# A change to a kernel

A Trainium2 kernel in raw Bass. Each change is traced through the code before it is run; then its result is given, and at the end why.

## The inputs

The reference program's inputs, by name, type and shape:

~~~text
x: float32 [16, 128, 512]
ctx_2048: float32 [16, 128, 512]
L0_attn_gamma: float32 [512]
L0_attn_Wq: float32 [512, 2048]
L0_attn_Wkv: float32 [512, 256]
L0_attn_Wo: float32 [2048, 512]
L0_xattn_w_in: float32 [384, 128]
L0_xattn_b_in: float32 [384]
L0_xattn_w_out: float32 [128, 128]
L0_xattn_b_out: float32 [128]
L0_xattn_w_ct: float32 [128, 128]
L0_xattn_b_ct: float32 [128]
L0_ffn_gate_w: float32 [2816, 512]
L0_ffn_down_w: float32 [512, 1408]
L0_ffn_gate_norm_w: float32 [512]
L0_ffn_down_norm_w: float32 [1408]
~~~

## The kernel

This version passes the check below. Parts that the changes do not touch are left out, as marked.

~~~python
import numpy as np
from contextlib import ExitStack
import concourse.bass as bass
from concourse import mybir
F32 = mybir.dt.float32
F32R = mybir.dt.float32r
BF16 = mybir.dt.bfloat16
ALU = mybir.AluOpType
ACT = mybir.ActivationFunctionType
AX = mybir.AxisListType
P = 128
B = 16
D = 512
KD = D // P
# ... lines 15 to 34 left out
    half = t["half"][:, 0:1].to_broadcast([P, B])
# ... lines 36 to 56 left out
            dve.tensor_tensor(t["scale"][:, :], t["r1"][:, :], t["r2"][:, :], ALU.mult).then_inc(dve_done, 1)
            dve.wait_ge(dve_done, 5)
        else:
            dve.tensor_copy(t["scale"][:, :], t["r1"][:, :]).then_inc(dve_done, 1)
            dve.wait_ge(dve_done, 2)
        dve.scalar_tensor_tensor(out=t["shift"][:, :], in0=mean, scalar=-1.0, in1=t["scale"][:, :],
                                 op0=ALU.mult, op1=ALU.mult)
# ... lines 64 to 66 left out
        def sem(name):
            return ctx.enter_context(nc.semaphore(name))
# ... lines 69 to 141 left out
def attention(nc, t):
    STEPS = U * NG
    TK = NG * P
    PAIRS = H // 2
# ... lines 146 to 149 left out
    with ExitStack() as ctx:
        def sb(name, shape, dt):
            return ctx.enter_context(nc.sbuf_tensor(f"a_{name}", shape, dt))
        def sem(name):
            return ctx.enter_context(nc.semaphore(f"a_{name}"))
# ... lines 155 to 178 left out
        rl = sb("rl", [P, 512], F32)
        oN = sb("oN", [P, 2, 512], F32)
        xh_ready = sem("xh_ready")
        q_full, q_free = sem("q_full"), sem("q_free")
# ... lines 183 to 188 left out
        lnl_ready, rl_ready = sem("lnl_ready"), sem("rl_ready")
        oN_ready = sem("oN_ready")
        y_full, x_new = sem("y_full"), sem("x_new")
        block = ctx.enter_context(nc.Block())
        def real(g):
            return not isinstance(g, int) or 0 <= g < G
# ... lines 195 to 235 left out
            def project(out, w_hi, w_lo):
                for k in range(KD):
                    pe.matmul(out, w_hi(k), xTh[:, k, :], start=(k == 0), stop=False)
                    pe.matmul(out, w_hi(k), xTl[:, k, :], start=False, stop=False)
                    mm = pe.matmul(out, w_lo(k), xTh[:, k, :], start=False, stop=(k == KD - 1))
                return mm
# ... lines 242 to 276 left out
            def values(g, par, s):
                cols = slice(s % NG * P, (s % NG + 1) * P)
                pe.wait_ge(pl_ready, done(g, STEPS, s))
                pe.wait_ge(oN_ready, free(g, STEPS, s))
                pe.wait_ge(rl_ready, free(g, STEPS, s))
                pe.matmul(Lb[:, :], t["onesR"][:, :], ph[:, :], start=True, stop=False)
                pe.matmul(Lb[:, :], t["onesR"][:, :], pl[:, :], start=False, stop=True)
                pe.matmul(Ob[:, :], vh[par][:, cols], ph[:, :], start=True, stop=False)
                pe.matmul(Ob[:, :], vh[par][:, cols], pl[:, :], start=False, stop=False)
                pe.matmul(Ob[:, :], vl[par][:, cols], ph[:, :], start=False, stop=True).then_inc(ol_full, 1)
# ... lines 287 to 318 left out
        def _(act):
# ... lines 320 to 322 left out
            def exponentials(g, s):
                act.wait_ge(s_shifted, done(g, STEPS, s, SH0))
                act.wait_ge(ol_full, free(g, STEPS, s))
                act.activation(pr[:, :], Sb[s % 2][:, :], ACT.Exp, scale=DH ** -0.5).then_inc(pr_ready, 1)
                act.wait_ge(pr_ready, done(g, STEPS, s, PR0))
                act.activation(ph[:, :], pr[:, :], ACT.Copy).then_inc(ph_ready, 1)
# ... lines 329 to 337 left out
            def step(g, par, s):
# ... lines 339 to 356 left out
        def _(pool):
# ... lines 358 to 363 left out
            def step(g, par, s):
                pg, ps = before(g, s, 1)
                if real(pg):
                    pool.wait_ge(ph_ready, done(pg, STEPS, ps))
                    pool.tensor_tensor(pl[:, :], pr[:, :], ph[:, :].bitcast(F32), ALU.subtract).then_inc(pl_ready, 1)
                if real(g):
                    pool.wait_ge(negm_ready, done(g, STEPS, s))
                    pool.wait_ge(s_shifted, free(g, STEPS, s))
                    pool.tensor_tensor(
                        Dg[0:32, :].rearrange("p (c i) -> p c i", i=32),
                        t["ident"][0:32, None, 0:32].to_broadcast([32, 16, 32]),
                        negm[:, :, None].to_broadcast([32, 16, 32]), ALU.mult).then_inc(dg_ready, 1)
                if s == STEPS - 2 and real(g + 1):
                    rotated_low(g + 1, 1 - par, 0)
                for pair_g, pair_par, m in pairs_at(g, par, s):
                    rotated_low(pair_g, pair_par, 1 + m)
            groups(pool, step)
        @block.vector
        def _(dve):
# ... lines 383 to 385 left out
            half = P // 2
            def rotate(g, par, r):
                n = KV + r
                width = rot_width(r)
                bank = qbank(par, n)
# ... lines 391 to 408 left out
            def maxima(g, s):
                dve.wait_ge(s_full, done(g, STEPS, s))
                dve.tensor_reduce(rmax[:, :], Sb[s % 2][:, :].rearrange("p (c i) -> p c i", i=32), AX.X, ALU.max,
                                  apply_transpose=True).then_inc(rmax_ready, 1)
                dve.wait_ge(rmax_ready, done(g, STEPS, s))
                for q in range(4):
                    dve.tensor_copy(mparts[:, q, :], rmax[32 * q:32 * q + 32, :]).then_inc(mparts_ready, 1)
                dve.wait_ge(mparts_ready, done(g, 4 * STEPS, 4 * s + 3))
                dve.wait_ge(dg_ready, free(g, STEPS, s))
                dve.tensor_reduce(negm[:, :], mparts[:, :, :].rearrange("p q c -> p c q"), AX.X, ALU.max,
                                  negate=True).then_inc(negm_ready, 1)
            def normalise(g, s):
                dve.wait_ge(rl_ready, done(g, STEPS, s, RL0))
                dve.wait_ge(y_full, free(g, STEPS, s))
                dve.tensor_tensor(oN[:, s % 2, :], Ob[:, :], rl[:, :], ALU.mult).then_inc(oN_ready, 1)
# ... lines 424 to 433 left out
            def step(g, par, s):
# ... lines 435 to 438 left out
                if s == STEPS - 2 and real(g + 1):
                    dve.wait_ge(v_hi, done(g + 1, 1, 0))
                    dve.tensor_tensor(vl[1 - par][:, :], qbank(1 - par, KV)[:, TK:2 * TK], vh[1 - par][:, :].bitcast(F32),
                                      ALU.subtract).then_inc(q_free, 1)
# ... lines 443 to 445 left out
                if s == STEPS - 3 and real(g + 1):
                    for j in range(NG):
                        dve.wait_ge(xT_hi, done(g + 1, NG, j))
                        cols = slice(j * P, (j + 1) * P)
                        dve.tensor_tensor(xTl[:, :, cols], qbank(1 - par, j)[:, :].rearrange("p (k c) -> p k c", k=KD),
                                          xTh[:, :, cols].bitcast(F32), ALU.subtract).then_inc(q_free, 1)
# ... lines 452 to 460 left out
                if s == STEPS - 4 and real(g + 1):
                    for j in range(NG):
                        b = (g + 1) * NG + j
                        row = t["X"][:, bass.ds(b, 1), :].rearrange("p a d -> p (a d)")
                        dve.tensor_scalar(xh[:, j, :], row, t["scale"][:, bass.ds(b, 1)], t["shift"][:, bass.ds(b, 1)],
                                          ALU.mult, ALU.add).then_inc(xh_ready, 1)
            groups(dve, step)
XH = 8
XD = P // XH
BAND = 64
TS = 64
NT = D // TS
PAIRS = XH // 2
WIN = 3 * TS
SLOTS = 8
Q_PARTS = (0, 1, 2, 0, 1, 0)
K_PARTS = (0, 0, 0, 1, 1, 2)
ROWS = len(Q_PARTS) * XD
SHIFTED = ROWS + 3
Q_RUNS = ((0, 0, 3), (3, 0, 2), (5, 0, 1))
K_RUNS = ((0, 0, 1), (1, 0, 1), (2, 0, 2), (4, 1, 2))
# ... lines 482 to 487 stand in the diff
        folded = ctx.enter_context(nc.semaphore("folded"))
        norm_gpsimd, norm_vector = norm_scales(nc, t, False, ctx)
        bv_out = ctx.enter_context(nc.psum_tensor("bv_out", [P, 512], F32))
        block = ctx.enter_context(nc.Block())
        band = ctx.enter_context(nc.sbuf_tensor("band_f32", [P, 3 * 4 * TS], F32))
        band_in = ctx.enter_context(nc.semaphore("band_in"))
        names = ("wqk", "bqk", "wv", "bv", "wout", "bout", "wct", "bct")
        @block.scalar
        def _(act):
            act.dma_start(band[:, :], dram["band"]).then_inc(band_in, 16)
            act.wait_ge(band_in, 16)
            act.activation(t["band"][:, :], band[:, :], ACT.Copy)
# ... lines 500 to 513 stand in the diff
        @block.vector
# ... lines 515 to 522 stand in the diff
def real(b):
    return not isinstance(b, int) or 0 <= b < B
def cross(nc, t, dram):
    with ExitStack() as ctx:
        def sb(name, shape, dt):
            return ctx.enter_context(nc.sbuf_tensor(f"x_{name}", shape, dt))
        def sem(name):
            return ctx.enter_context(nc.semaphore(f"x_{name}"))
        Sm = ctx.enter_context(nc.psum_tensor("Sm", [P, 2, 512], F32))
        Se = ctx.enter_context(nc.psum_tensor("Se", [P, 2, 512], F32))
# ... lines 533 to 588 stand in the diff
                p, hf = divmod(s, 2)
                for j in range(2):
                    first = 4 * hf + 2 * j
                    kind = {0: 0, NT - 2: 2}.get(first, 1)
                    masks = t["band"][:, kind * 4 * TS:(kind + 1) * 4 * TS].rearrange("p (a r c) -> p a r c", a=2, r=2)
                    for hh in range(2):
                        at = S[TS * hh:TS * hh + TS, j, 0:2 * WIN].rearrange("p (a w c) -> p a w c", a=2, w=3)[:, :, 0:3:2, :]
                        pe.matmul(at, t["ident_b"][:, TS * hh:TS * hh + TS], masks, start=True, stop=True, skip_group_check=True)
                for j in range(2):
                    for a in range(2):
                        tile = 4 * hf + 2 * j + a
# ... lines 600 to 729 stand in the diff
                            act.wait_ge(t["gate_sized"], s)
# ... lines 731 to 822 stand in the diff
                half = p // 2
# ... lines 824 to 882 stand in the diff
MAGIC = 1.5 * 2.0 ** 23
def setup_ffn(nc, t, dram):
    with ExitStack() as ctx:
        def sem(name):
            return ctx.enter_context(nc.semaphore(name))
        WIDTHS = (KD * 2 * F, KF * D)
# ... lines 889 to 905 left out
        def _(sp):
            sp.dma_start(w[1][:, :].rearrange("p (k n) -> p k n", k=KF), dram["downT"].rearrange("(k p) n -> p k n", p=P)).then_inc(down_in, 16)
            sp.wait_ge(down_in, 16)
        @block.gpsimd
        def _(pool):
            norm_gpsimd(pool)
            pool.dma_start(t["g1"][:, :], dram["g1"].rearrange("(a n) -> a n", a=1).to_broadcast([P, D])).then_inc(rows_in, 16)
            pool.dma_start(t["g2"][:, :], dram["g2"].rearrange("(a n) -> a n", a=1).to_broadcast([P, F])).then_inc(rows_in, 16)
            pool.wait_ge(rows_in, 32)
        @block.tensor
        def _(pe):
            for i in range(2):
                pe.wait_ge(sized, i + 1)
                pe.matmul(total[:, i:i + 1], t["ones"][:, :], size[:, i:i + 1], start=True, stop=True).then_inc(summed, 1)
        @block.scalar
        def _(act):
            def take_offset(n):
                i, a = PIECES[n]
                act.wait_ge(rounded, n + 1)
                act.activation(q[i][:, a:a + PIECE], w[i][:, a:a + PIECE], ACT.Copy, bias=-MAGIC).then_inc(whole, 1)
# ... lines 926 to 932 left out
        def _(dve):
            def factors(i):
                dve.wait_ge(summed, i + 1)
                dve.tensor_scalar(mean[:, i:i + 1], total[:, i:i + 1], 1.0 / (P * WIDTHS[i]), EPS, ALU.mult, ALU.max).then_inc(chain, 1)
# ... lines 937 to 973 left out
def ffn(nc, t, out):
    H0 = 2
    with ExitStack() as ctx:
        def sb(name, shape, dt):
            return ctx.enter_context(nc.sbuf_tensor(f"f_{name}", shape, dt))
        def sem(name):
            return ctx.enter_context(nc.semaphore(f"f_{name}"))
# ... lines 981 to 1026 left out
        def _(pe):
            def gate_up(b, par, c):
                lo, hi = CHUNKS[c]
                i = (par + c) % 2
                pe.wait_ge(h_ready, free(b, NC, c))
                for bank, at in ((Gb[i], 0), (Ub[i], F)):
                    for k in range(KD):
                        w = k * 2 * F + at
                        mm = pe.matmul(bank[:, 0:hi - lo], xqT[par][:, k * P:(k + 1) * P], t["gateQ"][:, w + lo:w + hi],
                                       start=(k == 0), stop=(k == KD - 1))
                mm.then_inc(gu_full, 1)
            def step(b, par):
# ... lines 1039 to 1042 left out
                if real(b - 1):
# ... lines 1044 to 1046 left out
                    for k in range(KF):
                        mm = pe.transpose(T2[:, k * P:(k + 1) * P], hq[:, k * P:(k + 1) * P], t["ident_b"][:, :])
# ... lines 1049 to 1116 left out
                    pool.tensor_tensor(rms[:, :], hms[:, :], t["half"][:, :], ALU.pow).then_inc(rms_ready, 1)
# ... lines 1118 to 1135 left out
        def _(dve):
            dve.sem_inc(h_ready, H0)
            def row(name, b):
                return t[name][:, bass.ds(b, 1), :].rearrange("p a d -> p (a d)")
# ... lines 1140 to 1142 left out
                dve.tensor_scalar(xn[:, :], row("X", b), t["scale"][:, bass.ds(b, 1)], t["shift"][:, bass.ds(b, 1)],
                                  ALU.mult, ALU.add).then_inc(xn_ready, 1)
# ... lines 1145 to 1167 left out
            def hidden(b, par, c):
                lo, hi = CHUNKS[c]
# ... lines 1170 to 1179 left out
            def hidden_maximum(b, c):
                lo, hi = CHUNKS[c]
# ... lines 1182 to 1208 left out
            def step(b, par):
# ... lines 1210 to 1237 left out
def program(nc, dram, out):
    with ExitStack() as ctx:
        def sb(name, shape, dt):
            return ctx.enter_context(nc.sbuf_tensor(name, shape, dt))
        t = {
            "X": sb("X", [P, B, D], F32),
            "ident": sb("ident", [P, P], F32), "ident_b": sb("ident_b", [P, P], BF16),
            "ones": sb("ones", [P, P], F32), "onesR": sb("onesR", [P, P], F32R),
            "half": sb("half", [P, 1], F32), "Dg": sb("Dg", [P, 512], F32R),
# ... lines 1247 to 1252 left out
        with ExitStack() as own:
            def sa(name, shape, dt):
                t[name] = own.enter_context(nc.sbuf_tensor(name, shape, dt))
# ... lines 1256 to 1269 left out
        t["gate_in"] = gate_stack.enter_context(nc.semaphore("gate_in"))
        t["gate_sized"] = gate_stack.enter_context(nc.semaphore("gate_sized"))
        with ExitStack() as own:
            def sa(name, shape, dt):
                t[name] = own.enter_context(nc.sbuf_tensor(name, shape, dt))
            sa("band", [P, 3 * 4 * TS], BF16)
# ... lines 1276 to 1291 stand in the diff
            def sa(name, shape, dt):
                t[name] = own.enter_context(nc.sbuf_tensor(name, shape, dt))
            sa("gateQ", [P, KD * 2 * F], BF16)
            sa("downQ", [P, KF * D], BF16)
            sa("g1", [P, D], F32)
            sa("g2", [P, F], F32)
# ... lines 1298 to 1300 left out
def constants():
# ... lines 1302 to 1305 left out
    row, col = np.arange(P)[:, None] % TS, np.arange(TS)[None, :]
    below, above = np.where(col >= row, 0.0, -BIG), np.where(col <= row, 0.0, -BIG)
    none = np.full((P, TS), -BIG)
    return {
        "band": np.concatenate([none, above, below, above, below, above, below, above, below, above, below, none], axis=1).astype(np.float32),
        "ident": np.eye(P, dtype=np.float32),
        "cos": np.concatenate([cos, cos]).astype(np.float32),
        "sinS": np.concatenate([sin, -sin]).astype(np.float32),
        "causal": np.where(key > query, -BIG, 0.0).astype(np.float32),
    }
def cross_layout(w_in, b_in, w_out, b_out, w_ct, b_ct):
    cols = (np.arange(XD)[:, None] + np.arange(XH)[None, :] * XD).reshape(-1)
# ... lines 1318 to 1327 stand in the diff
def kernel(**inputs):
    import concourse.bacc as _bacc
    from concourse.bass_utils import run_bass_kernel_spmd as _run
    nc = _bacc.Bacc("TRN2", target_bir_lowering=False, num_devices=1)
    arrays = {f"in_{name}": np.ascontiguousarray(inputs[key]) for name, key in INS.items()}
    laid_out = cross_layout(*[inputs["L0_xattn_" + name] for name in ("w_in", "b_in", "w_out", "b_out", "w_ct", "b_ct")])
    laid_out |= {"gateT": np.asarray(inputs["L0_ffn_gate_w"]).T, "downT": np.asarray(inputs["L0_ffn_down_w"]).T}
    arrays |= {f"in_{name}": np.ascontiguousarray(a) for name, a in (constants() | laid_out).items()}
    dram = {name[3:]: nc.dram_tensor(name, a.shape, mybir.dt.from_np(a.dtype), kind="ExternalInput").ap()
# ... lines 1337 to 1341 left out
~~~

## The check

Each version is built for the chip and then run in the instruction-level simulator with its race detector on. The run must end, and the outputs must be finite and agree with the reference within bounds. A version can fail by a data race, a semaphore race, a deadlock, NaN or inf, wrong values, a read of memory that it has not written, or a refusal by the build. The simulator fills memory that was never written with NaN and refuses most reads of bytes that still belong to an earlier tile.

## Change 1, to the kernel above

~~~diff
--- before.py
+++ after.py
@@ -482,6 +482,8 @@
 GATE_PIECES = 8
 def window(tile):
     return max(0, (tile - 1) * TS), min(D, (tile + 2) * TS)
+def slot_of(p, hh):
+    return p // 2 * 4 + hh * 2 + p % 2
 def setup_cross(nc, t, dram):
     with ExitStack() as ctx:
         w_in = ctx.enter_context(nc.semaphore("w_in"))
@@ -500,14 +502,17 @@
         @block.sync
         def _(sp):
             for name in names:
-                sp.dma_start(t[name][:, :], dram[name]).then_inc(w_in, 16)
+                dst = t[name][:, :, :] if name == "wout" else t[name][:, :]
+                sp.dma_start(dst, dram[name]).then_inc(w_in, 16)
             sp.wait_ge(w_in, 16 * len(names))
             sp.dma_start(t["gate_f32"][:, :].rearrange("p (k n) -> p k n", k=KD),
                          dram["gateT"].rearrange("(k p) n -> p k n", p=P)).then_inc(t["gate_in"], 16)
         @block.tensor
         def _(pe):
             pe.wait_ge(w_in, 16 * len(names))
-            pe.matmul(bv_out[:, 0:1], t["wout"][:, :], t["bv"][:, :], start=True, stop=True).then_inc(folded, 1)
+            for hh in range(2):
+                mm = pe.matmul(bv_out[:, 0:1], t["wout"][:, hh, :], t["bv"][:, hh:hh + 1], start=(hh == 0), stop=(hh == 1))
+            mm.then_inc(folded, 1)
         @block.gpsimd
         def _(pool):
             norm_gpsimd(pool)
@@ -515,8 +520,9 @@
         def _(dve):
             norm_vector(dve, (lambda: dve.memset(t["Vw"][1][:, :, :], 1.0),))
             dve.memset(t["Vw"][0][:, :, :], 1.0)
-            for i in range(2):
-                dve.memset(t["K"][i][ROWS:SHIFTED, :, :], 1.0)
+            dve.memset(t["mx"][:, :, :], 0.0)
+            for k in t["K"]:
+                dve.memset(k[ROWS:SHIFTED, :, :], 1.0)
             dve.wait_ge(w_in, 16 * len(names))
             dve.wait_ge(folded, 1)
             dve.tensor_tensor(t["bo"][:, :], bv_out[:, 0:1], t["bout"][:, :], ALU.add)
@@ -533,56 +539,39 @@
         XY = ctx.enter_context(nc.psum_tensor("XY", [P, 2, 512], F32))
         Ab = ctx.enter_context(nc.psum_tensor("Ab", [P, 512], F32))
         Bb = ctx.enter_context(nc.psum_tensor("Bb", [P, 512], F32))
-        x1 = [sb(f"x1{i}", [P, D], F32) for i in range(2)]
-        Q, K, Vw = t["Q"], t["K"], t["Vw"]
+        x1 = [sb(f"x1{i}", [P, D], F32) for i in range(3)]
+        Q, K, Vw, mx = t["Q"], t["K"], t["Vw"], t["mx"]
         qp, kp = sb("qp", [P, 3, D], BF16), sb("kp", [P, 3, D], BF16)
         qr, kr = sb("qr", [P, D], F32), sb("kr", [P, D], F32)
-        mx = sb("mx", [P, 2, 16], F32)
-        mr = [sb(f"mr{i}", [16, P], F32) for i in range(2)]
-        m3 = [sb(f"m3{i}", [16, 3, P], BF16) for i in range(2)]
-        ex = [sb(f"ex{i}", [P, PAIRS, NT * WIN], F32) for i in range(2)]
-        oU = sb("oU", [P, 2, D], F32)
-        oN = sb("oN", [P, D], F32)
-        rl = sb("rl", [P, D], F32)
+        mr = [sb(f"mr{i}", [32, TS], F32) for i in range(2)]
+        m3 = [sb(f"m3{i}", [32, 3, TS], BF16) for i in range(2)]
+        ex = sb("ex", [P, PAIRS, NT * WIN], F32)
+        oU, rl = sb("oU", [P, 2, D], F32), sb("rl", [P, 2, D], F32)
         gate = sb("gate", [P, D], F32)
         ctxb = sb("ctxb", [P, D], F32)
         parts = {"q": nc.dram_tensor("q_parts", (3, P, D), BF16, kind="Internal").ap(),
                  "k": nc.dram_tensor("k_parts", (3, P, D), BF16, kind="Internal").ap()}
         x1_ready = sem("x1_ready")
         q_full, k_full, v_full, t_full = sem("q_full"), sem("k_full"), sem("v_full"), sem("t_full")
-        out_full, wct_full, pv_begun, pv_full = sem("out_full"), sem("wct_full"), sem("pv_begun"), sem("pv_full")
+        out_full, wct_full, pv_full = sem("out_full"), sem("wct_full"), sem("pv_full")
         q_high, q_rest, q_mid, q_low = sem("q_high"), sem("q_rest"), sem("q_mid"), sem("q_low")
         k_high, k_rest, k_mid, k_low = sem("k_high"), sem("k_rest"), sem("k_mid"), sem("k_low")
-        q_kept, k_kept = sem("q_kept"), sem("k_kept")
-        parts_free, rows_free = sem("parts_free"), sem("rows_free")
-        qk_in = [sem(f"qk_in{i}") for i in range(2)]
+        q_kept, k_kept, q_in, k_in = sem("q_kept"), sem("k_kept"), sem("q_in"), sem("k_in")
         m_high, m_rest, m_mid, m_low = sem("m_high"), sem("m_rest"), sem("m_mid"), sem("m_low")
         m_in = [sem(f"m_in{i}") for i in range(2)]
         sm_full, mx_ready, se_full, ex_ready = sem("sm_full"), sem("mx_ready"), sem("se_full"), sem("ex_ready")
-        v_ready, o_ready, o_in = sem("v_ready"), sem("o_ready"), sem("o_in")
+        v_ready, o_ready, sums_ready = sem("v_ready"), sem("o_ready"), sem("sums_ready")
         ln_ready, rl_ready, oN_ready = sem("ln_ready"), sem("rl_ready"), sem("oN_ready")
         gate_ready, ctx_in, y_ready, x_new = sem("gate_ready"), sem("ctx_in"), sem("y_ready"), sem("x_new")
         block = ctx.enter_context(nc.Block())
-        QK_IN = 16 * (len(Q_RUNS) + len(K_RUNS))
-        M_IN = 16 * 6
-        O_IN = 16 * 4
-        def wait(eng, signal, count, most=None):
-            if isinstance(count, int):
-                if most is not None:
-                    count = min(count, most)
-                if count <= 0:
-                    return
-            eng.wait_ge(signal, count)
-        def steps(eng, step):
-            for b in range(-2, 3):
-                step(b, b % 2)
-            with eng.Fori(0, 5) as i:
-                step(i * 2 + 3, 1)
-                step(i * 2 + 4, 0)
-            for b in range(B - 3, B + 2):
-                step(b, b % 2)
-        def row(name, b):
-            return t[name][:, bass.ds(b, 1), :].rearrange("p a d -> p (a d)")
+        Q_IN, K_IN = 16 * len(Q_RUNS), 16 * len(K_RUNS)
+        M_IN = 16 * 3
+        def wait(eng, signal, count):
+            if count > 0:
+                eng.wait_ge(signal, count)
+        def steps(step):
+            for b in range(-3, B + 2):
+                step(b)
         @block.tensor
         def _(pe):
             def unit(S, rows, s, still, moving):
@@ -600,130 +589,135 @@
                         lo, hi = window(tile)
                         col = a * WIN + lo - (tile - 1) * TS
                         for hh in range(2):
-                            h = p + 4 * hh
+                            h = slot_of(p, hh)
                             mm = pe.matmul(S[TS * hh:TS * hh + TS, j, col:col + hi - lo],
                                            still[0:rows, h, tile * TS:(tile + 1) * TS], moving[0:rows, h, lo:hi],
                                            start=False, stop=True, skip_group_check=True)
                 return mm
-            def maximum_scores(b, par, s):
-                if s % 4 == 0:
-                    wait(pe, qk_in[s // 4], QK_IN * (b + 1))
+            def maximum_scores(b, s):
+                if s == 0:
+                    wait(pe, q_in, Q_IN * (b + 1))
+                    wait(pe, k_in, K_IN * (b + 1))
                 wait(pe, mx_ready, SLOTS * b + s)
-                unit(Sm, ROWS, s, Q[par], K[par]).then_inc(sm_full, 1)
-            def shifted_scores(b, par, s):
+                unit(Sm, ROWS, s, Q[b % 3], K[b % 3]).then_inc(sm_full, 1)
+            def shifted_scores(b, s):
                 if s % 4 == 0:
                     wait(pe, m_in[s // 4], M_IN * (b + 1))
                 wait(pe, ex_ready, SLOTS * b + s)
-                unit(Se, SHIFTED, s, K[par], Q[par]).then_inc(se_full, 1)
+                unit(Se, SHIFTED, s, K[b % 3], Q[b % 3]).then_inc(se_full, 1)
             def maxima_turned(b, half):
                 wait(pe, mx_ready, SLOTS * b + 4 * half + 4)
-                pe.transpose(Bb[0:16, 0:P], mx[:, half, :], t["ident"][:, :]).then_inc(t_full, 1)
-            def project(bank, b, par, at):
+                pe.matmul(Bb[0:32, 0:TS], mx[:, half, 16:48], t["ident"][:, 0:TS], start=True, stop=False)
+                pe.matmul(Bb[0:32, 0:TS], mx[:, half, 0:32], t["ident"][:, TS:P], start=False, stop=True).then_inc(t_full, 1)
+            def project(b, at):
                 wait(pe, x1_ready, b + 1)
-                return pe.matmul(bank[:, :], t["wqk"][:, at:at + P], x1[par][:, :], start=True, stop=True)
-            def values(b, par):
+                return pe.matmul(Ab[:, :], t["wqk"][:, at:at + P], x1[b % 3][:, :], start=True, stop=True)
+            def values(b):
                 wait(pe, ex_ready, SLOTS * (b + 1))
                 wait(pe, v_ready, b + 1)
                 wait(pe, o_ready, b)
-                pe.sem_inc(pv_begun, 1)
                 for tile in range(NT):
                     lo, hi = window(tile)
                     at = tile * WIN + lo - (tile - 1) * TS
                     for p in range(PAIRS):
                         for hh in range(2):
-                            mm = pe.matmul(XY[32 * p:32 * p + 32, hh, lo:hi], Vw[par][TS * hh:TS * hh + TS, tile, 32 * p:32 * p + 32],
-                                           ex[par][TS * hh:TS * hh + TS, p, at:at + hi - lo],
+                            mm = pe.matmul(XY[32 * p:32 * p + 32, hh, lo:hi], Vw[b % 2][TS * hh:TS * hh + TS, tile, 32 * p:32 * p + 32],
+                                           ex[TS * hh:TS * hh + TS, p, at:at + hi - lo],
                                            start=(tile == 0), stop=True, skip_group_check=True)
                 mm.then_inc(pv_full, 1)
-            def step(b, par):
+            def step(b):
                 for s in range(SLOTS):
                     if real(b + 1):
-                        maximum_scores(b + 1, 1 - par, s)
-                    if real(b):
-                        shifted_scores(b, par, s)
+                        maximum_scores(b + 1, s)
                     if s == 0:
                         if real(b):
                             wait(pe, gate_ready, b - 1)
                             maxima_turned(b, 1)
-                        if real(b + 2):
-                            wait(pe, v_ready, b + 1)
-                            project(Ab, b + 2, par, 0).then_inc(q_full, 1)
-                    if s == 1 and real(b + 2):
-                        wait(pe, m_rest, 2 * (b + 1))
-                        project(Bb, b + 2, par, P).then_inc(k_full, 1)
-                    if s == 2 and real(b - 1):
-                        values(b - 1, 1 - par)
+                        if real(b + 1):
+                            wait(pe, k_rest, min(b + 3, B))
+                            for c in range(KD):
+                                mm = pe.matmul(Ab[:, c * P:(c + 1) * P], x1[(b + 1) % 3][:, c * P:(c + 1) * P], t["wv"][:, :],
+                                               start=True, stop=True)
+                            mm.then_inc(v_full, 1)
+                        if real(b - 1):
+                            values(b - 1)
+                    if real(b):
+                        shifted_scores(b, s)
                     if s == 3 and real(b - 2):
-                        wait(pe, q_rest, b + 3, B)
+                        wait(pe, v_ready, min(b + 2, B))
+                        wait(pe, y_ready, b - 1)
                         wait(pe, x_new, b - 2)
-                        wait(pe, y_ready, b - 1)
                         pe.matmul(Ab[:, :], t["wct"][:, :], gate[:, :], start=True, stop=True).then_inc(wct_full, 1)
                     if s == 4 and real(b + 1):
-                        wait(pe, k_rest, b + 3, B)
+                        wait(pe, m_rest, 2 * (b + 1))
                         maxima_turned(b + 1, 0)
-                    if s == 5 and real(b + 1):
-                        wait(pe, q_rest, b + 3, B)
+                    if s == 5 and real(b + 3):
+                        wait(pe, k_rest, b + 3)
+                        wait(pe, v_ready, b + 2)
                         wait(pe, x_new, b - 1)
-                        for c in range(KD):
-                            mm = pe.matmul(Ab[:, c * P:(c + 1) * P], x1[1 - par][:, c * P:(c + 1) * P], t["wv"][:, :],
-                                           start=True, stop=True)
-                        mm.then_inc(v_full, 1)
-                    if s == 7 and real(b - 1):
-                        wait(pe, m_rest, 2 * (b + 1) + 1, 2 * B)
+                        project(b + 3, 0).then_inc(q_full, 1)
+                    if s == 6 and real(b - 1):
+                        wait(pe, m_rest, min(2 * (b + 1) + 1, 2 * B))
                         wait(pe, oN_ready, b)
-                        pe.matmul(Bb[:, :], t["wout"][:, :], oN[:, :], start=True, stop=True).then_inc(out_full, 1)
-            steps(pe, step)
+                        for hh in range(2):
+                            mm = pe.matmul(Bb[:, :], t["wout"][:, hh, :], oU[:, hh, :], start=(hh == 0), stop=(hh == 1))
+                        mm.then_inc(out_full, 1)
+                    if s == 7 and real(b + 3):
+                        wait(pe, q_rest, b + 4)
+                        project(b + 3, P).then_inc(k_full, 1)
+            steps(step)
         @block.scalar
         def _(act):
             act.preload_act_table_set("natural_log_exp_and_others")
-            def exponentials(b, par, s):
+            def exponentials(b, s):
                 p, hf = divmod(s, 2)
                 wait(act, se_full, SLOTS * b + s + 1)
                 if s == 0:
-                    wait(act, pv_full, b - 1)
-                act.activation(ex[par][:, p, 4 * hf * WIN:4 * (hf + 1) * WIN].rearrange("p (j c) -> p j c", j=2),
+                    wait(act, pv_full, b)
+                act.activation(ex[:, p, 4 * hf * WIN:4 * (hf + 1) * WIN].rearrange("p (j c) -> p j c", j=2),
                                Se[:, :, 0:2 * WIN], ACT.Exp, scale=XD ** -0.5).then_inc(ex_ready, 1)
             def maxima_high(b, half):
                 wait(act, t_full, 2 * b + half + 1)
                 wait(act, m_in[half], M_IN * b)
-                act.activation(m3[half][:, 0, :], Bb[0:16, 0:P], ACT.Copy).then_inc(m_high, 1)
-            def high(bank, dst, bias, b, full, kept, ready):
+                act.activation(m3[half][:, 0, :], Bb[0:32, 0:TS], ACT.Copy).then_inc(m_high, 1)
+            def high(dst, bias, b, full, kept, ready):
                 wait(act, full, b + 1)
                 wait(act, kept, 16 * b)
-                act.activation(dst[:, 0, :], bank[:, :], ACT.Identity, bias=bias).then_inc(ready, 1)
+                act.activation(dst[:, 0, :], Ab[:, :], ACT.Identity, bias=bias).then_inc(ready, 1)
             def middle(dst, rest, b, rest_ready, ready):
                 wait(act, rest_ready, b + 1)
                 act.activation(dst[:, 1, :], rest[:, :], ACT.Copy).then_inc(ready, 1)
-            def step(b, par):
+            def step(b):
                 for s in range(SLOTS):
-                    if s == 0 and real(b - 2):
-                        wait(act, out_full, b - 1)
-                        wait(act, wct_full, b - 2)
-                        act.activation(gate[:, :], Bb[:, :], ACT.Relu, bias=t["bo"][:, 0:1]).then_inc(gate_ready, 1)
-                    if s == 1 and real(b):
-                        maxima_high(b, 1)
-                    if s == 1 and real(b + 2):
-                        high(Ab, qp, t["bqk"][:, 0:1], b + 2, q_full, q_kept, q_high)
-                    if s == 2 and real(b + 2):
-                        high(Bb, kp, t["bqk"][:, 1:2], b + 2, k_full, k_kept, k_high)
-                        middle(qp, qr, b + 2, q_rest, q_mid)
-                    if s == 3:
+                    if s == 0:
+                        if real(b + 2):
+                            high(kp, t["bqk"][:, 1:2], b + 2, k_full, k_kept, k_high)
+                        if real(b):
+                            maxima_high(b, 1)
                         if real(b - 1):
                             wait(act, pv_full, b)
-                            wait(act, o_in, O_IN * (b - 1))
+                            wait(act, out_full, b - 1)
                             act.activation(oU[:, :, :], XY[:, :, :], ACT.Copy).then_inc(o_ready, 1)
-                        if real(b + 2):
-                            middle(kp, kr, b + 2, k_rest, k_mid)
+                    if s == 1 and real(b + 2):
+                        middle(kp, kr, b + 2, k_rest, k_mid)
+                    if s == 3 and real(b - 1):
+                        wait(act, sums_ready, b)
+                        act.activation(rl[:, :, :], rl[:, :, :], ACT.Ln).then_inc(ln_ready, 1)
+                        wait(act, ln_ready, b)
+                        act.activation(rl[:, :, :], rl[:, :, :], ACT.Exp, scale=-1.0).then_inc(rl_ready, 1)
                     if s == 5 and real(b + 1):
                         maxima_high(b + 1, 0)
-                    if s == 6 and real(b - 1):
-                        wait(act, o_in, O_IN * b)
-                        act.activation(rl[:, :], rl[:, :], ACT.Ln).then_inc(ln_ready, 1)
-                        wait(act, ln_ready, b)
-                        act.activation(rl[:, :], rl[:, :], ACT.Exp, scale=-1.0).then_inc(rl_ready, 1)
+                    if s == 6 and real(b + 3):
+                        high(qp, t["bqk"][:, 0:1], b + 3, q_full, q_kept, q_high)
+                    if s == 7 and real(b + 3):
+                        middle(qp, qr, b + 3, q_rest, q_mid)
                     if real(b):
-                        exponentials(b, par, s)
-                    if isinstance(b, int) and b == B - 1:
+                        exponentials(b, s)
+                    if s == 7 and real(b - 1):
+                        wait(act, out_full, b)
+                        wait(act, wct_full, b - 1)
+                        act.activation(gate[:, :], Bb[:, :], ACT.Relu, bias=t["bo"][:, 0:1]).then_inc(gate_ready, 1)
+                    if b == B - 1:
                         if s == 0:
                             act.wait_ge(t["gate_in"], 16)
                         else:
@@ -731,92 +725,78 @@
                         n = KD * 2 * F // GATE_PIECES
                         act.activation(t["junk"][:, :], t["gate_f32"][:, s * n:(s + 1) * n], ACT.Abs,
                                        accum_out=t["gate_part"][:, s:s + 1]).then_inc(t["gate_sized"], 1)
-            steps(act, step)
+            steps(step)
         @block.gpsimd
         def _(pool):
             def maxima_low(b, half):
                 n = 2 * b + half
                 wait(pool, m_rest, n + 1)
-                pool.tensor_tensor(m3[half][:, 1, :], mr[half][:, :], t["ones"][0:16, :], ALU.mult).then_inc(m_mid, 1)
+                pool.tensor_tensor(m3[half][:, 1, :], mr[half][:, :], t["ones"][0:32, 0:TS], ALU.mult).then_inc(m_mid, 1)
                 wait(pool, m_mid, n + 1)
                 pool.tensor_tensor(m3[half][:, 2, :], mr[half][:, :], m3[half][:, 1, :], ALU.subtract).then_inc(m_low, 1)
             def low(dst, rest, b, mid, ready):
                 wait(pool, mid, b + 1)
                 pool.tensor_tensor(dst[:, 2, :], rest[:, :], dst[:, 1, :], ALU.subtract).then_inc(ready, 1)
-            def step(b, par):
-                for s in range(SLOTS):
-                    if s == 0 and real(b - 2):
-                        wait(pool, gate_ready, b - 1)
-                        wait(pool, ctx_in, 16 * (b - 1))
-                        pool.tensor_tensor(gate[:, :], gate[:, :], ctxb[:, :], ALU.mult).then_inc(y_ready, 1)
-                    if s == 1 and real(b):
-                        maxima_low(b, 1)
-                    if s == 2 and real(b + 2):
-                        low(qp, qr, b + 2, q_mid, q_low)
-                    if s == 3 and real(b + 2):
-                        low(kp, kr, b + 2, k_mid, k_low)
-                    if s == 5 and real(b + 1):
-                        maxima_low(b + 1, 0)
-                    if s == 6 and real(b - 1):
-                        wait(pool, rl_ready, b)
-                        pool.tensor_tensor(oN[:, :], oN[:, :], rl[:, :], ALU.mult).then_inc(oN_ready, 1)
-            steps(pool, step)
+            def step(b):
+                if real(b + 2):
+                    low(qp, qr, b + 2, q_mid, q_low)
+                if real(b):
+                    maxima_low(b, 1)
+                if real(b - 2):
+                    wait(pool, gate_ready, b - 1)
+                    wait(pool, ctx_in, 16 * (b - 1))
+                    pool.tensor_tensor(gate[:, :], gate[:, :], ctxb[:, :], ALU.mult).then_inc(y_ready, 1)
+                if real(b + 2):
+                    low(kp, kr, b + 2, k_mid, k_low)
+                if real(b - 1):
+                    wait(pool, rl_ready, b)
+                    pool.tensor_tensor(oU[:, :, :], oU[:, :, :], rl[:, :, :], ALU.mult).then_inc(oN_ready, 1)
+                if real(b + 1):
+                    maxima_low(b + 1, 0)
+            steps(step)
         @block.sync
         def _(sp):
-            def keep(name, src, b, done_sem, kept):
-                for half in range(2):
-                    wait(sp, qk_in[half], QK_IN * b)
-                sp.sem_inc(parts_free, 1)
+            def keep(name, src, b, done_sem, read, runs, kept):
+                wait(sp, read, runs * b)
                 wait(sp, done_sem, b + 1)
                 sp.dma_start(parts[name].rearrange("j p t -> p j t"), src[:, :, :]).then_inc(kept, 16)
-            def spread(b, par, half, last):
-                wait(sp, se_full, last)
-                sp.sem_inc(rows_free, 1)
-                wait(sp, q_kept, 16 * (b + 1))
-                wait(sp, k_kept, 16 * (b + 1))
-                for tiles, name, runs in ((Q, "q", Q_RUNS), (K, "k", K_RUNS)):
-                    for to, first, n in runs:
-                        rows = parts[name][first:first + n].rearrange("j (d g h) t -> (j d) g (h t)", d=XD, g=2)
-                        sp.dma_start(tiles[par][to * XD:(to + n) * XD, :, :].rearrange("r (g h) t -> r g (h t)", g=2)[:, :, half * 2 * D:(half + 1) * 2 * D],
-                                     rows[:, :, half * 2 * D:(half + 1) * 2 * D]).then_inc(qk_in[half], 16)
-            def maxima_rows(b, par, half):
+            def spread(name, tiles, runs, b, kept, landed):
+                wait(sp, kept, 16 * (b + 1))
+                wait(sp, se_full, SLOTS * (b - 2))
+                for to, first, n in runs:
+                    sp.dma_start(tiles[b % 3][to * XD:(to + n) * XD, :, :].rearrange("r h t -> r (h t)"),
+                                 parts[name][first:first + n].rearrange("j (d h) t -> (j d) (h t)", d=XD)).then_inc(landed, 16)
+            def maxima_rows(b, half):
                 wait(sp, m_low, 2 * b + half + 1)
                 for k in range(3):
-                    for hh in range(2):
-                        to = bass.AP(Q[par], (ROWS + k) * XH * D + (half * 2 + 4 * hh) * D, [[XH * D, 1], [TS, 16], [1, TS]])
-                        sp.dma_start(to, m3[half][:, k, TS * hh:TS * hh + TS]).then_inc(m_in[half], 16)
-            def step(b, par):
-                if real(b + 1):
-                    spread(b + 1, 1 - par, 1, SLOTS * b)
+                    to = bass.AP(Q[b % 3], (ROWS + k) * XH * D + half * 4 * D, [[XH * D, 1], [TS, 32], [1, TS]])
+                    sp.dma_start(to, m3[half][:, k, :]).then_inc(m_in[half], 16)
+            def step(b):
+                if real(b + 2):
+                    keep("q", qp, b + 2, q_low, q_in, Q_IN, q_kept)
                 if real(b):
-                    maxima_rows(b, par, 1)
+                    maxima_rows(b, 1)
+                if real(b + 2):
+                    keep("k", kp, b + 2, k_low, k_in, K_IN, k_kept)
                 if real(b - 1):
                     wait(sp, y_ready, b - 1)
-                    sp.dma_start(ctxb[:, :], dram["ctx"][bass.ds(b - 1, 1), :, :].rearrange("a t d -> t (a d)")).then_inc(ctx_in, 16)
+                    sp.dma_start(ctxb[:, :], dram["ctx"][b - 1]).then_inc(ctx_in, 16)
                 if real(b + 2):
-                    keep("q", qp, b + 2, q_low, q_kept)
-                    keep("k", kp, b + 2, k_low, k_kept)
-                if real(b - 1):
-                    wait(sp, o_ready, b)
-                    wait(sp, out_full, b - 1)
-                    for hh in range(2):
-                        sp.dma_start(oN[TS * hh:TS * hh + TS, :], oU[0:P:2, hh, :]).then_inc(o_in, 16)
-                        sp.dma_start(rl[TS * hh:TS * hh + TS, :], oU[1:P:2, hh, :]).then_inc(o_in, 16)
+                    spread("q", Q, Q_RUNS, b + 2, q_kept, q_in)
+                    spread("k", K, K_RUNS, b + 2, k_kept, k_in)
                 if real(b + 1):
-                    maxima_rows(b + 1, 1 - par, 0)
-                if real(b + 2):
-                    spread(b + 2, par, 0, SLOTS * b + 4)
-            steps(sp, step)
+                    maxima_rows(b + 1, 0)
+            steps(step)
         @block.vector
         def _(dve):
-            def normalised(b, par):
-                wait(dve, v_full, b - 1)
-                dve.tensor_scalar(x1[par][:, :], row("X", b), t["scale"][:, bass.ds(b, 1)], t["shift"][:, bass.ds(b, 1)],
+            def normalised(b):
+                wait(dve, v_full, b - 2)
+                dve.tensor_scalar(x1[b % 3][:, :], t["X"][:, b, :], t["scale"][:, b:b + 1], t["shift"][:, b:b + 1],
                                   ALU.mult, ALU.add).then_inc(x1_ready, 1)
-            def rest(bank, src, dst, bias, b, high_ready, low_ready, ready):
+            def rest(src, dst, bias, b, high_ready, low_ready, ready):
                 wait(dve, high_ready, b + 1)
                 wait(dve, low_ready, b)
-                dve.scalar_tensor_tensor(out=dst[:, :], in0=bank[:, :], scalar=bias, in1=src[:, 0, :],
+                dve.scalar_tensor_tensor(out=dst[:, :], in0=Ab[:, :], scalar=bias, in1=src[:, 0, :],
                                          op0=ALU.add, op1=ALU.subtract).then_inc(ready, 1)
             def maxima(b, s):
                 p, hf = divmod(s, 2)
@@ -824,59 +804,65 @@
                 wait(dve, sm_full, SLOTS * b + s + 1)
                 if s % 4 == 0:
                     wait(dve, t_full, 2 * b - 1 + half)
-                at = (p % 2) * NT + 4 * hf
+                at = 16 + (p % 2) * NT + 4 * hf
                 dve.tensor_reduce(mx[:, half, at:at + 4].rearrange("p (j a) -> p j a", j=2),
                                   Sm[:, :, 0:2 * WIN].rearrange("p j (a c) -> p j a c", a=2), AX.X, ALU.max,
                                   negate=True).then_inc(mx_ready, 1)
             def maxima_rest(b, half):
                 wait(dve, m_high, 2 * b + half + 1)
                 wait(dve, m_low, 2 * b + half - 1)
-                dve.tensor_tensor(mr[half][:, :], Bb[0:16, 0:P], m3[half][:, 0, :], ALU.subtract).then_inc(m_rest, 1)
-            def head_values(b, par):
+                dve.tensor_tensor(mr[half][:, :], Bb[0:32, 0:TS], m3[half][:, 0, :], ALU.subtract).then_inc(m_rest, 1)
+            def head_values(b):
                 wait(dve, v_full, b + 1)
                 wait(dve, pv_full, b - 1)
                 for hh in range(2):
                     for odd in range(2):
-                        dst = Vw[par][TS * hh:TS * hh + TS, odd:NT:2, 0:P:2]
-                        src = Ab[TS * odd:TS * odd + TS, :].rearrange("p (c n) -> p c n", c=KD)[:, :, hh * TS:(hh + 1) * TS]
+                        dst = Vw[b % 2][TS * hh:TS * hh + TS, odd:NT:2, :].rearrange("p c (q u d) -> p c q u d", q=PAIRS, u=2)[:, :, :, 0, :]
+                        src = Ab[TS * odd:TS * odd + TS, :].rearrange("p (c y q d) -> p c y q d", c=KD, y=2, q=PAIRS)[:, :, hh]
                         ins = dve.tensor_copy(dst, src)
                 ins.then_inc(v_ready, 1)
             def statistics(b):
                 wait(dve, x_new, b + 1)
                 dve.bn_stats(t["stats"][:, b, :], t["X"][:, b, :])
-            def step(b, par):
-                if isinstance(b, int) and b == -2:
-                    normalised(0, 0)
+            def step(b):
+                if b == -3:
+                    normalised(0)
                 for s in range(SLOTS):
-                    if s == 1 and real(b):
-                        maxima_rest(b, 1)
-                    if s == 1 and real(b + 2):
-                        rest(Ab, qp, qr, t["bqk"][:, 0:1], b + 2, q_high, q_low, q_rest)
-                    if s == 2 and real(b + 2):
-                        rest(Bb, kp, kr, t["bqk"][:, 1:2], b + 2, k_high, k_low, k_rest)
+                    if s == 0 and real(b + 2):
+                        rest(kp, kr, t["bqk"][:, 1:2], b + 2, k_high, k_low, k_rest)
+                    if real(b + 1):
+                        maxima(b + 1, s)
+                    if s == 0:
+                        if real(b):
+                            maxima_rest(b, 1)
+                        if real(b + 1):
+                            head_values(b + 1)
+                    if s == 1 and real(b - 1):
+                        wait(dve, o_ready, b)
+                        wait(dve, oN_ready, b - 1)
+                        dve.stream_shuffle(rl[:, :, :].rearrange("p a c -> p (a c)"), oU[:, :, :].rearrange("p a c -> p (a c)"),
+                                           [XD + i % XD for i in range(32)]).then_inc(sums_ready, 1)
+                    if s == 2 and real(b + 4):
+                        normalised(b + 4)
                     if s == 4 and real(b - 2):
                         wait(dve, wct_full, b - 1)
-                        dve.scalar_tensor_tensor(out=row("X", b - 2), in0=Ab[:, :], scalar=t["bct"][:, 0:1], in1=row("X", b - 2),
+                        dve.scalar_tensor_tensor(out=t["X"][:, b - 2, :], in0=Ab[:, :], scalar=t["bct"][:, 0:1], in1=t["X"][:, b - 2, :],
                                                  op0=ALU.add, op1=ALU.add).then_inc(x_new, 1)
                     if s == 5 and real(b + 1):
                         maxima_rest(b + 1, 0)
-                    if s == 6 and real(b + 1):
-                        head_values(b + 1, 1 - par)
                     if s == 6 and real(b + 3):
-                        normalised(b + 3, 1 - par)
-                    if real(b + 1):
-                        maxima(b + 1, s)
-                    if isinstance(b, int) and b >= B - 1 and s % 2 == 1:
+                        rest(qp, qr, t["bqk"][:, 0:1], b + 3, q_high, q_low, q_rest)
+                    if b >= B - 1 and s % 2 == 1:
                         first = (b - B + 1) * 4 + s // 2
                         if b < B + 1 and first < B - 2:
                             for at in (first, first + 8):
                                 if at < B - 2:
                                     statistics(at)
-                if isinstance(b, int) and b == B:
+                if b == B:
                     statistics(B - 2)
-                if isinstance(b, int) and b == B + 1:
+                if b == B + 1:
                     statistics(B - 1)
-            steps(dve, step)
+            steps(step)
 CHUNKS = [(c, min(F, c + 512)) for c in range(0, F, 512)]
 NC = len(CHUNKS)
 assert NC == 3
@@ -1276,16 +1262,17 @@
             sa("wqk", [P, 2 * P], F32)
             sa("bqk", [P, 2], F32)
             sa("wv", [P, P], F32)
-            sa("bv", [P, 1], F32)
-            sa("wout", [P, P], F32)
+            sa("bv", [P, 2], F32)
+            sa("wout", [P, 2, P], F32)
+            sa("mx", [P, 2, 48], F32)
             sa("bout", [P, 1], F32)
             sa("bo", [P, 1], F32)
             sa("wct", [P, P], F32)
             sa("bct", [P, 1], F32)
             sa("junk", [P, KD * 2 * F // GATE_PIECES], F32)
             t["Vw"] = [own.enter_context(nc.sbuf_tensor(f"Vw{i}", [P, NT, P], F32)) for i in range(2)]
-            t["Q"] = [own.enter_context(nc.sbuf_tensor(f"Q{i}", [P, XH, D], BF16)) for i in range(2)]
-            t["K"] = [own.enter_context(nc.sbuf_tensor(f"K{i}", [P, XH, D], BF16)) for i in range(2)]
+            t["Q"] = [own.enter_context(nc.sbuf_tensor(f"Q{i}", [P, XH, D], BF16)) for i in range(3)]
+            t["K"] = [own.enter_context(nc.sbuf_tensor(f"K{i}", [P, XH, D], BF16)) for i in range(3)]
             setup_cross(nc, t, dram)
             cross(nc, t, dram)
         with ExitStack() as own:
@@ -1318,10 +1305,15 @@
     cols = np.concatenate([cols, P + cols])
     w_in, w_out = np.asarray(w_in), np.asarray(w_out)
     b_in, b_out, b_ct = np.asarray(b_in), np.asarray(b_out), np.asarray(b_ct)
+    heads = np.array([[slot_of(p, hh) for p in range(PAIRS)] for hh in range(2)])
+    dims = (heads[:, :, None] * XD + np.arange(XD)).reshape(-1)
+    bv, wout = np.zeros((PAIRS, 2, XD, 2), np.float32), np.zeros((PAIRS, 2, XD, 2, P), np.float32)
+    bv[:, 0] = b_in[2 * P + dims].reshape(2, PAIRS, XD).transpose(1, 2, 0)
+    wout[:, 0] = w_out.T[dims].reshape(2, PAIRS, XD, P).transpose(1, 2, 0, 3)
     return {
         "wqk": w_in[cols].T, "bqk": b_in[cols].reshape(2, P).T,
-        "wv": w_in[2 * P:].T, "bv": b_in[2 * P:].reshape(P, 1),
-        "wout": w_out.T, "bout": b_out.reshape(P, 1), "wct": np.asarray(w_ct), "bct": b_ct.reshape(P, 1),
+        "wv": w_in[2 * P + dims].T, "bv": bv.reshape(P, 2),
+        "wout": wout.reshape(P, 2, P), "bout": b_out.reshape(P, 1), "wct": np.asarray(w_ct), "bct": b_ct.reshape(P, 1),
     }
 INS = {"x": "x", "gamma": "L0_attn_gamma", "Wq": "L0_attn_Wq", "Wkv": "L0_attn_Wkv", "Wo": "L0_attn_Wo",
        "ctx": "ctx_2048", "g1": "L0_ffn_gate_norm_w", "g2": "L0_ffn_down_norm_w"}
~~~

### Trace

1. Hunks in order.
- `slot_of(p, hh)` is new.
- Setup: `wout` becomes `[P,2,P]` and `bv` becomes `[P,2]`. The fold is two accumulating matmuls into `bv_out`. `mx` is zeroed, and rows 96..98 of three `K` tiles are set to 1.
- Cross buffers: three `x1`, `Q` and `K`; one `ex`; `mr`/`m3` of 32 rows × 64; `rl` `[P,2,D]`; `oN` gone. `qk_in` splits into `q_in` and `k_in`; `o_in` is replaced by `sums_ready`.
- PE: q, k, v and wct all go through `Ab`; turned maxima and output go through `Bb`; `values` moves to s=0.
- ACT, Pool, SP and DVE schedules are moved, and all loops are unrolled over b=-3..17.
- Allocation and host weight layout change.

2. Head order. For half=p//2, `slot_of` gives slot 4·half + 2·hh + p%2. The maxima land in `mx` columns 16 + (p%2)·8 + tile. The first turning matmul uses columns 16:48, so output rows 0..15 are partitions 0..63 and rows 16..31 add zero. The second uses 0:32, so rows 16..31 are partitions 64..127. Row r is therefore hh·16 + (p%2)·8 + tile. `maxima_rows` writes row r at `half * 4 * D` + 64r, which is head 4·half + r//8 = 4·half + 2hh + p%2. This equals the slot. Columns outside 16:32 are never written after `dve.memset(t["mx"]...)`, so no NaN enters the sum.

3. Values. `wv` columns are ordered (hh, p, d), and the source `(c y q d)` at y=hh goes to destination `(q u d)` at u=0. Each 32-row quadrant of `XY` then holds 16 outputs and 16 sums, from the ones left by the Vw memset. The shuffle list is 16..31 twice, so `rl` is sums in all rows and Ln sees only positive numbers. Host `wout[:, 0]` and `bv[:, 0]` have shapes (4,16,2,128) and (4,16,2), matching the transposes; the u=1 rows are zero. The accumulation closes with start on hh=0, stop on hh=1.

4. Is the shuffle legal? It takes fp32 in SBUF, the same 128 partitions each side, 1024 elements, with routing inside each 32-partition group. The Trainium skill describes a 32-way permute on the Vector engine and shows nothing against this form.

5. `Ab` in a middle step b=5. v of 6 at s=0 waits `k_rest` 8, which covers k of sample 7 projected at step 4 s=7. DVE copies v and raises `v_ready` to 7. wct of sample 3 at s=3 waits `v_ready` 7. q of sample 8 at s=5 waits `x_new` 4, the read of that wct. k of 8 at s=7 waits `q_rest` 9. ACT `high` precedes DVE `rest` through `q_high`/`k_high`, so the two readers do not meet on the bank.

6. Tail of `Ab`: at b=13, `real(b + 3)` is false, so q and its `x_new` wait vanish. wct of sample 11 is read at DVE s=4. v of 15 at b=14 s=0 waits only `k_rest` 16, long met. Is that read unordered? Before it, `maximum_scores(15, 0)` waits `mx_ready` 120, raised by maxima(14,7) on DVE at step 13 s=7, which follows the `x_new` instruction on the same queue. DVE is strict FIFO as the Trainium skill's PSUM page states, with several dependent instructions between. The order holds.

7. `Bb`. turned(b,1) waits `gate_ready` b-1; turned(b+1,0) waits `m_rest` 2(b+1); out waits `m_rest` 2(b+1)+1. At b=16 there is no turned(16,1), so does out(15) overwrite before gate(14) is read? wct(14) earlier in the step waits `y_ready` 15, which Pool raises after `gate_ready` 15. That covers it.

8. Triple buffers. spread(b+2) writes slot (b-1)%3 after `se_full` 8b, all eight shifted units of b-1. Maxima rows of a sample follow its spread on the same SP queue, hence the same wait. `x1[(b+4)%3]` waits `v_full` b+2, the v of b+1, which PE runs after that sample's q and k.

9. DMA counts. `keep(b+2)` waits `q_in` 48(b+2), so only one sample's q spread is in flight; k likewise with 64. `m_in[half]` rises 48 per sample, and `maxima_high` waits `M_IN * b` before refilling. Every wait is for a full total, so partial counts cannot be mistaken.

10. Single `ex`: exponentials(b,0) waits `pv_full` b, the values of b-1, which PE runs at step b s=0 ahead of shifted_scores(b,0). Vw[(b+1)%2] waits `pv_full` b. `oU` waits `out_full` b-1; the shuffle waits `o_ready` b and `oN_ready` b-1; Pool waits `rl_ready` b, after the shuffle's read through `sums_ready`.

11. Deadlock question, step b. PE s=0 needs `k_rest` b+3, DVE's first item; that needs `k_high`, ACT's first item; that needs k from PE step b-1. DVE `head_values` waits `pv_full` b; PE values need only `ex_ready` 8b, `v_ready` b and `o_ready` b-1, all from step b-1. DVE's maxima(b+1,0) needs the spread of b+1, SP step b-1. Shifted unit 4 needs `maxima_rows(b,1)`, behind keep q; `q_mid` is from ACT step b-1 s=7. SP's `y_ready` b-1 needs Pool's gate, from ACT step b-1 s=7. At s=6 out needs Pool's `oN_ready`, from ACT s=3 and DVE s=1. k at s=7 needs `q_rest` b+4, DVE s=6, after maxima 6. No cycle appears.

12. First trips: at b=-3, normalised(0), then q of 0 waits `x1_ready` 1, then k waits `q_rest` 1. At b=-2 the keeps and spreads run. At b=-1 max(0) starts with q_in 48 and k_in 64. Last trip: b=17 runs wct(15) with `x_new` 15, then statistics(15) with `x_new` 16.

13. Space. `Q`/`K` add 16 KiB and `x1` 2 KiB, against 24 KiB saved on `ex`; growth is negative during cross. PSUM stays at 8 banks. All five engines now call `steps(step)`, and no use of the removed `row` remains in the printed cross code.

14. The riskiest access is v of sample 15 over wct's `Ab`, closed by `wait(pe, mx_ready, SLOTS * b + s)` and DVE order. Nothing found fails, so a pass is forecast, with remaining doubt on the shuffle call's exact rules.

Verdict before the run: it passes the check (chance of passing: 84 in 100).

### Result

The version passed the check. It also gave the right result on a Trainium2 chip.

## Why change 1 passed

A near version failed with a data race:

~~~text
PsumBankConflict: PSUM bank conflict (core 0): Activation READ(Ab) and the earlier PE WRITE(Ab) both use PSUM bank 6, partitions 0-31, and nothing orders them: the earlier instruction is PE instruction #2789 and engine Activation is only synchronized with PE instructions through #2788.
Prior Instruction I-4246 :  PE Matmult wait:S[x_x1_ready]>=2 out=[dt.float32@Ab_set:[[512, 128], [1, 512]]] in=[dt.float32@x_x11_set:[[512, 128], [1, 512]], dt.float32@wqk_set:[[256, 128], [1, 128]]] start_tensor_calc=True stop_tensor_calc=True tile_size=(128, 128) tile_position=(0, 0)  update:S[x_q_full]++1
[cut]
~~~

From that version to this one:

~~~diff
--- before.py
+++ after.py
@@ -653,4 +653,5 @@
                         maxima_turned(b + 1, 0)
                     if s == 5 and real(b + 3):
+                        wait(pe, k_rest, b + 3)
                         wait(pe, v_ready, b + 2)
                         wait(pe, x_new, b - 1)
~~~

The weakest place is the pipeline's fill. `Ab` now serves q, k, v and wct. From b=-1 on, `wait(pe, k_rest, min(b + 3, B))` ahead of v already proves that k of sample b+2 has been read before q is projected at s=5. At b=-2 that block is skipped, since `real(b + 1)` is false for sample -1. The other two waits written in the q block have counts `b + 2` = 0 and `b - 1` = -3, which `if count > 0` drops. The wait inside `project`, `x1_ready` 2, is met by `normalised(1)` at b=-3, before DVE reads k of sample 0.

Only `wait(pe, k_rest, b + 3)`, here `k_rest` 1, then holds q of sample 1 until DVE's `rest` has read k of sample 0. That `rest` waits `k_high`, so ACT's read is covered too.

The near version lacks that line. Its message names a PE write waiting `x_x1_ready` >= 2 and raising `x_q_full`: q of sample 1. Activation was synchronized through #2788, likely k of sample 0, and #2789 is the next PE instruction, with no PE work between them at b=-2. The reader is likely `high(kp, ...)`; the message does not name its instruction.

The deciding rule, an unordered pair of engines on one bank and the same partitions, comes from the message. The Trainium skill's PSUM page says the same per bank and 32-partition quadrant.

The trace in hindsight. One detail is false: step 11 says the counts that `values` needs are all from step b-1, but `v_ready` b is raised by `head_values(b - 1)` at step b-2. That is earlier still, so its conclusion stands. Step 5 comes nearest to the cause: it pairs k with the later v on `Ab`, and q with the later k. It does so only at b=5, where v's `k_rest` 8 already covers q, and it never mentions q's own `k_rest` wait. Step 12 runs the first trips but passes b=-2 with "the keeps and spreads run", so the one trip where that wait matters was not traced. Step 14 names v of sample 15 as the riskiest access; its closing line holds, but the near version failed elsewhere. The pass settles for the simulator and builder the doubt of steps 4 and 14 about the shuffle, and the separate chip run gave the right result.

To carry over. When several producers share one PSUM bank in a software pipeline, trace the fill trips where a neighbouring block is skipped and waits with counts of zero or less vanish, and check that each overwrite is still ordered after the last reader.
